# State-space attention layer followed by a top-two mixture-of-experts feed-forward

A Trainium2 kernel in raw Bass, and a series of changes to it. Each change is traced through the code, then its result is given.

The kernel runs two phases on five engine streams that are ordered only by hand-written semaphores. In the first phase, `batches` software-pipelines NB batches with lags of up to three: the input norm, the projection, a state scan chosen by a runtime flag, the output projection, the residual and second norm, and the router that scatters token numbers and weights into `table`. In the second phase, `tiles` walks NT tiles of 128 rows: Pool gathers rows, the tensor engine runs the expert matmuls, and Pool adds the weighted result into `out`. Buffers such as `x_in`, `xs` and `gate` come in pairs indexed by batch parity, while `state`, `stats`, `mv`, `var` and the PSUM tensors are shared by successive batches. `Chain` counts the vector engine's own links on one semaphore, so that a dependent vector instruction can wait for an earlier one.

## The inputs

The reference program's inputs, by name, type and shape:

~~~text
L0_attn_x: float32 [16, 512, 256]
L0_attn_W_in: float32 [768, 256]
L0_attn_W_out: float32 [256, 384]
L0_attn_A_log: float32 [384, 8]
L0_attn_B: float32 [384, 8]
L0_attn_C: float32 [384, 8]
L0_attn_ln_in_g: float32 [256]
L0_attn_ln_in_b: float32 [256]
L0_attn_ln_out_g: float32 [256]
L0_attn_ln_out_b: float32 [256]
L0_ffn_w1: float32 [8, 1024, 256]
L0_ffn_w2: float32 [8, 256, 512]
L0_ffn_router_w: float32 [8, 256]
~~~

## The kernel

This version passes the check below.

~~~python
from contextlib import ExitStack
import concourse.bass as bass
from concourse import mybir
F32 = mybir.dt.float32
BF16 = mybir.dt.bfloat16
I32 = mybir.dt.int32
U32 = mybir.dt.uint32
ALU = mybir.AluOpType
ACT = mybir.ActivationFunctionType
AX_X = mybir.AxisListType.X
P = 128
LN_EPS = 1e-5
CLIP = 5.0
TANH_CLIP = 0.9999092042625951
PAD_TOKEN = 1 << 20
def lagged(m, u, d, count, n=2):
    if isinstance(m, int) and not 0 <= n * m + u - d < count:
        return None
    return n * m + (u - d), (u - d) % n, m + (u - d) // n
def first(b, n):
    return isinstance(b, int) and b < n
def wait_apart(eng, held, met, *waits):
    ready = []
    for n, (sem, value) in enumerate(waits):
        if not isinstance(value, int):
            at = held.get((eng.engine, n)) or held.setdefault((eng.engine, n), eng.alloc_register(f"apart{n}"))
            eng.reg_mov(at, value)
            value = at
        ready.append((sem, value))
    eng.wait_ge(*met)
    for sem, value in ready:
        eng.wait_ge(sem, value)
class Chain:
    def __init__(self, eng, sem, per):
        self.eng, self.sem, self.per = eng, sem, per
    def begin(self, b):
        self.b, self.k = b, 0
    def link(self, ins):
        ins.then_inc(self.sem, 1)
        self.k += 1
        assert self.k <= self.per
    def wait(self):
        if not first(self.b, 1) or self.k:
            self.eng.wait_ge(self.sem, self.per * self.b + self.k)
    def step(self, ins):
        self.link(ins)
        self.wait()
    def wait_apart(self, held, met):
        wait_apart(self.eng, held, met, (self.sem, self.per * self.b + self.k))
    def end(self):
        assert self.k == self.per, (self.k, self.per)
def build(nc, x, w_in_t, w_out_t, a_log, b_in, c_out, g_in, bias_in, g_out, bias_out,
          w1_t, w2_t, router_t, out):
    NB, L, D = x.shape
    CT = L // P
    KD = D // P
    DI = w_in_t.shape[1] // 2
    NC = DI // P
    NS = a_log.shape[1]
    E, _, I2 = w1_t.shape
    I = I2 // 2
    KI = I // P
    T = NB * L
    TOP = 2
    NT = T * TOP // P + E
    REGION = T
    ROWS = E * REGION + P * E
    x_v = x.rearrange("b (c p) d -> b p c d", p=P)
    out_v = out.rearrange("b (c p) d -> b p c d", p=P)
    out_rows = out.rearrange("b l d -> (b l) d")
    r_rows = nc.dram_tensor("expert_input_rows", [T, D], F32).ap()
    r_v = r_rows.rearrange("(b c p) d -> b p c d", p=P, c=CT)
    table = nc.dram_tensor("slot_table", [ROWS, 2], I32).ap()
    with ExitStack() as ctx:
        def sb(name, shape, dt=F32):
            return ctx.enter_context(nc.sbuf_tensor(name, shape, dt))
        def psum(name):
            return ctx.enter_context(nc.psum_tensor(name, [P, 512], F32))
        def sem(name):
            return ctx.enter_context(nc.semaphore(name))
        w1 = sb("w1", [P, KD, E * I2])
        w2 = sb("w2", [P, KI, E * D])
        wi = sb("wi", [P, KD, 2 * DI])
        wo = sb("wo", [P, NC, D])
        rw = sb("rw", [P, KD, E])
        gout = sb("gout", [P, D])
        bout = sb("bout", [P, D])
        gin = sb("gin", [P, KD])
        bin_ = sb("bin", [P, KD])
        ident = sb("ident", [P, P])
        upper = sb("upper", [P, P], BF16)
        onesb = sb("onesb", [P, P], BF16)
        ones1 = sb("ones1", [P, 1])
        mhalf = sb("mhalf", [P, CT])
        iota8 = sb("iota8", [P, E])
        ids = sb("ids", [P, CT])
        alog = sb("alog", [P, NC, NS])
        bmat = sb("bmat", [P, NC, NS])
        cmat = sb("cmat", [P, NC, NS])
        dec = sb("dec", [P, NC, NS])
        ssm_t = sb("ssm_t", [P, NC, NS])
        ssm_u = sb("ssm_u", [P, NC, NS])
        wsum = sb("wsum", [P, NC])
        viol = sb("viol", [P, 1])
        general = sb("general", [1, 1], I32)
        pbias = sb("pbias", [P, 2 * NC])
        decay_row = sb("decay_row", [P, NC, L])
        x_in = [sb(f"x_in{i}", [P, CT, D]) for i in range(2)]
        x_res = [sb(f"x_res{i}", [P, CT, D]) for i in range(2)]
        xhat = sb("xhat", [P, CT, D])
        xhat_t = [sb(f"xhat_t{i}", [P, KD, L]) for i in range(2)]
        xs = [sb(f"xs{i}", [P, NC, L]) for i in range(2)]
        gate = [sb(f"gate{i}", [P, NC, L]) for i in range(2)]
        state = sb("state", [P, NC, L])
        o = [sb(f"o{i}", [P, CT, D]) for i in range(2)]
        r = [sb(f"r{i}", [P, CT, D]) for i in range(2)]
        r_t = sb("r_t", [P, KD, L])
        stats = sb("stats", [P, 3, CT, 6])
        mv = sb("mv", [P, 3, CT, 2])
        var = sb("var", [P, 3, CT])
        rstd = sb("rstd", [P, 3, CT])
        lg = sb("lg", [P, CT, E])
        mx = sb("mx", [P, CT])
        ex = sb("ex", [P, CT, E])
        den = sb("den", [P, CT])
        prob = sb("prob", [P, CT, E])
        top = sb("top", [P, CT, 8])
        top_i = sb("top_i", [P, CT, 8], U32)
        top_f = sb("top_f", [P, CT, TOP])
        hot = sb("hot", [P, TOP, CT, E])
        mask = sb("mask", [P, CT, E], BF16)
        before = sb("before", [P, CT + 1, E], BF16)
        slot_f = sb("slot_f", [P, CT, E])
        pick = sb("pick", [P, TOP, CT, E])
        slot_sum = sb("slot_sum", [P, TOP, CT])
        slot = [sb(f"slot{i}", [P, TOP, CT], U32) for i in range(2)]
        row = [sb(f"row{i}", [P, TOP, CT, 2], I32) for i in range(2)]
        cnt = sb("cnt", [P, E])
        n_e = sb("n_e", [1, E])
        step128 = sb("step128", [1, T // P])
        cmp_t = x_in[0][0:1, 0:2, :].rearrange("p c d -> p (c d)").rearrange("p (e n) -> p e n", e=E)
        tiles_e = sb("tiles_e", [1, E])
        ones8 = sb("ones8", [1, E])
        incl = sb("incl", [1, E])
        tile_no = sb("tile_no", [1, NT])
        past, past_t = (x_in[i][0:1, :, :].rearrange("p c d -> p (c d)")[:, 0:NT * (E - 1)]
                        .rearrange("p (n e) -> p n e", e=E - 1) for i in range(2))
        e_of = sb("e_of", [1, NT])
        start_of = sb("start_of", [1, NT])
        row_f = sb("row_f", [1, NT])
        tile_e = sb("tile_e", [1, NT], I32)
        tile_row = sb("tile_row", [1, NT], I32)
        tb = [sb(f"tb{i}", [P, 2], I32) for i in range(4)]
        xg_t = [xs[i][:, 0, 0:D].rearrange("p (k q) -> p k q", k=KD) for i in range(2)]
        act_s = [xs[i][:, 1, 0:I] for i in range(2)]
        act_y = [xs[i][:, 2, 0:I] for i in range(2)]
        y_t = [gate[i][:, 0, 0:I].rearrange("p (k q) -> p k q", k=KI) for i in range(2)]
        xg = [state[:, i, 0:D] for i in range(2)]
        y_out = [state[:, i, D:2 * D] for i in range(2)]
        pad_src = w1[:, 0, 0:ROWS // P * 2].bitcast(I32)
        PT = [psum("PT0"), psum("PT1")]
        PG = [psum("PG0"), psum("PG1")]
        PO = [psum("PO0"), psum("PO1")]
        PR = psum("PR")
        PM = psum("PM")
        m_logit = PM[:, 0:CT * E].rearrange("p (c e) -> p c e", e=E)
        m_rank = PM[:, 64:64 + (CT + 1) * E].rearrange("p (c e) -> p c e", e=E)
        m_bias = PM[:, 128:128 + 2 * NC]
        m_viol = PM[0:1, 140:141]
        s_const = sem("s_const")
        s_wload = sem("s_wload")
        s_x = [sem(f"s_x{i}") for i in range(2)]
        s_xr = [sem(f"s_xr{i}") for i in range(2)]
        s_out = [sem(f"s_out{i}") for i in range(2)]
        s_padset = sem("s_padset")
        s_pad = sem("s_pad")
        s_pool0 = sem("s_pool0")
        s_setup = sem("s_setup")
        s_exp0 = sem("s_exp0")
        s_bias_mm = sem("s_bias_mm")
        s_ready = sem("s_ready")
        s_biascopy = sem("s_biascopy")
        s_flag = sem("s_flag")
        s_a_dve = sem("s_a_dve")
        s_a_var = sem("s_a_var")
        s_a_rstd = sem("s_a_rstd")
        s_xhat = sem("s_xhat")
        s_tx = sem("s_tx")
        s_txc = sem("s_txc")
        s_proj = sem("s_proj")
        s_projc = sem("s_projc")
        s_clipped = sem("s_clipped")
        s_b_dve = sem("s_b_dve")
        s_z = sem("s_z")
        s_omm = sem("s_omm")
        s_o = sem("s_o")
        s_c_dve = sem("s_c_dve")
        s_c_var = sem("s_c_var")
        s_c_rstd = sem("s_c_rstd")
        s_resb = sem("s_resb")
        s_xnew = sem("s_xnew")
        s_r = sem("s_r")
        s_d_dve = sem("s_d_dve")
        s_tr = sem("s_tr")
        s_trc = sem("s_trc")
        s_logit = sem("s_logit")
        s_lg = sem("s_lg")
        s_ex = sem("s_ex")
        s_mask = sem("s_mask")
        s_rank = sem("s_rank")
        s_rankread = sem("s_rankread")
        s_slot = sem("s_slot")
        s_rows = [sem(f"s_rows{i}") for i in range(2)]
        s_tiles = sem("s_tiles")
        s_tile_tab = sem("s_tile_tab")
        s_tb = [sem(f"s_tb{i}") for i in range(4)]
        s_xgset = sem("s_xgset")
        s_xg = [sem(f"s_xg{i}") for i in range(2)]
        s_gt = sem("s_gt")
        s_gtc = sem("s_gtc")
        s_h = sem("s_h")
        s_silu = sem("s_silu")
        s_y = sem("s_y")
        s_yt = sem("s_yt")
        s_ytc = sem("s_ytc")
        s_mo = sem("s_mo")
        s_yout = sem("s_yout")
        s_add = [sem(f"s_add{i}") for i in range(2)]
        held = {}
        block = ctx.enter_context(nc.Block())
        PEEL, LAGS = 4, 3
        def batches(eng, step):
            for s in range(PEEL):
                step(s // 2, s % 2)
            with eng.Fori(PEEL // 2, NB // 2) as m:
                for u in range(2):
                    step(m, u)
            for s in range(NB, NB + LAGS):
                step(s // 2, s % 2)
        U = 4
        def tiles(eng, step, ahead=0):
            last = NT // U - (1 if ahead else 0)
            for s in range(U):
                step(0, s)
            with eng.Fori(1, last) as m:
                for u in range(U):
                    step(m, u)
            for s in range(U * last, NT + 1):
                step(s // U, s % U)
        def tile(m, u, d):
            at = lagged(m, u, d, NT, U)
            return at and (at[0], at[1] % 2, at[2] * (U // 2) + at[1] // 2, at[1], at[2])
        N_CONST = 12
        @block.sync
        def _(sp):
            def load_x(at):
                b, par, half = at
                if not first(b, 2):
                    sp.wait_ge(s_xhat, CT * (b - 1))
                sp.dma_start(x_in[par][:, :, :], x_v[b]).then_inc(s_x[par], 16)
            load_x((0, 0, 0))
            for dst, src in ((wi[:, :, :], w_in_t.rearrange("(k p) n -> p k n", p=P)),
                             (gin[:, :], g_in),
                             (bin_[:, :], bias_in),
                             (alog[:, :, :], a_log.rearrange("(c p) d -> p c d", p=P)),
                             (bmat[:, :, :], b_in.rearrange("(c p) d -> p c d", p=P)),
                             (cmat[:, :, :], c_out.rearrange("(c p) d -> p c d", p=P)),
                             (wo[:, :, :], w_out_t.rearrange("(c p) n -> p c n", p=P)),
                             (rw[:, :, :], router_t.rearrange("(k p) e -> p k e", p=P)),
                             (gout[:, :], g_out.partition_broadcast(P)),
                             (bout[:, :], bias_out.partition_broadcast(P))):
                sp.dma_start(dst, src).then_inc(s_const, 16)
            load_x((1, 1, 0))
            sp.wait_ge(s_padset, 1)
            sp.dma_start(table.rearrange("(p n) t -> p (n t)", p=P), pad_src).then_inc(s_pad, 16)
            sp.wait_ge(s_pad, 16)
            for e in range(E):
                sp.dma_start(w1[:, :, e * I2:(e + 1) * I2],
                             w1_t[e].rearrange("(k p) n -> p k n", p=P)).then_inc(s_wload, 16)
                sp.dma_start(w2[:, :, e * D:(e + 1) * D],
                             w2_t[e].rearrange("(k p) n -> p k n", p=P)).then_inc(s_wload, 16)
            def step(m, u):
                nxt = lagged(m, u, -2, NB)
                if nxt:
                    load_x(nxt)
                at = lagged(m, u, 1, NB)
                if at:
                    b, par, half = at
                    if not first(b, 2):
                        sp.wait_ge(s_out[par], 32 * half)
                    sp.dma_start(x_res[par][:, :, :], x_v[b]).then_inc(s_xr[par], 16)
                at = lagged(m, u, 2, NB)
                if at:
                    b, par, half = at
                    sp.wait_ge(s_xnew, CT * (b + 1))
                    sp.dma_start(out_v[b], x_res[par][:, :, :]).then_inc(s_out[par], 16)
                    sp.wait_ge(s_r, CT * (b + 1))
                    sp.dma_start(r_v[b], r[par][:, :, :]).then_inc(s_out[par], 16)
            for s in range(PEEL):
                step(s // 2, s % 2)
            with sp.Fori(PEEL // 2, NB // 2 - 1) as m:
                for u in range(2):
                    step(m, u)
            for s in range(NB - 2, NB + LAGS):
                step(s // 2, s % 2)
            sp.wait_ge(s_tiles, 2)
            for i in range(2):
                sp.wait_ge(s_rows[i], 16 * TOP * CT * NB // 2)
            def load_rows(j, i, uses):
                if not first(j, 4):
                    sp.wait_ge(s_add[i % 2], 16 * (2 * uses - 1 if i < 2 else 2 * uses))
                at = sp.value_load(tile_row[0:1, bass.ds(j, 1)], min_val=0, max_val=ROWS - P)
                sp.dma_start(tb[i][:, :], table[bass.ds(at, P), :]).then_inc(s_tb[i], 16)
            for j in range(4):
                load_rows(j, j, 0)
            with sp.Fori(1, NT // 4) as q:
                for i in range(4):
                    load_rows(4 * q + i, i, q)
            for i in range(2):
                sp.wait_ge(s_add[i], 16 * (NT // 2))
        @block.gpsimd
        def _(pool):
            for n, (t, v) in enumerate(((ident, 0.0), (upper, 0.0), (onesb, 1.0), (ones1, 1.0), (mhalf, -0.5),
                                        (decay_row, 1.0), (ones8, 1.0))):
                pool.memset(t[:], v).then_inc(s_pool0, 1)
            pool.memset(pad_src, 0).then_inc(s_pool0, 1)
            pool.memset(before[:], 0.0).then_inc(s_pool0, 1)
            pool.wait_ge(s_pool0, 9)
            pool.affine_select(out=ident[:], in_=ident[:], compare_op=ALU.not_equal, fill=1.0,
                               base=0, pattern=[[-1, P]], channel_multiplier=1).then_inc(s_pool0, 1)
            pool.affine_select(out=upper[:], in_=upper[:], compare_op=ALU.is_ge, fill=1.0,
                               base=0, pattern=[[-1, P]], channel_multiplier=1).then_inc(s_pool0, 1)
            pool.memset(pad_src.rearrange("p (n t) -> p n t", t=2)[:, :, 0], PAD_TOKEN).then_inc(s_padset, 1)
            pool.iota(iota8[:], pattern=[[1, E]], base=0, channel_multiplier=0,
                      allow_small_or_imprecise_dtypes=True).then_inc(s_pool0, 1)
            pool.iota(ids[:], pattern=[[P, CT]], base=0, channel_multiplier=1,
                      allow_small_or_imprecise_dtypes=True).then_inc(s_pool0, 1)
            pool.iota(cnt[:], pattern=[[REGION, E]], base=0, channel_multiplier=0,
                      allow_small_or_imprecise_dtypes=True).then_inc(s_pool0, 1)
            pool.iota(step128[:], pattern=[[P, T // P]], base=0, channel_multiplier=0,
                      allow_small_or_imprecise_dtypes=True).then_inc(s_pool0, 1)
            pool.iota(tile_no[:], pattern=[[1, NT]], base=0, channel_multiplier=0,
                      allow_small_or_imprecise_dtypes=True).then_inc(s_pool0, 1)
            pool.wait_ge(s_const, 160)
            def step(m, u):
                if at := lagged(m, u, 0, NB):
                    b, par, half = at
                    pool.wait_ge(s_a_var, b + 1)
                    pool.tensor_tensor(rstd[:, 0, :], var[:, 0, :], mhalf[:], ALU.pow).then_inc(s_a_rstd, 1)
                if at := lagged(m, u, 2, NB):
                    b, par, half = at
                    pool.wait_ge(s_xr[par], 16 * (half + 1))
                    for c in range(CT):
                        pool.tensor_tensor(x_res[par][:, c, :], x_res[par][:, c, :], bout[:],
                                           ALU.add).then_inc(s_resb, 1)
                    for n in range(2):
                        pool.wait_ge(s_c_var, 2 * b + n + 1)
                        pool.tensor_tensor(rstd[:, 1 + n, :], var[:, 1 + n, :], mhalf[:],
                                           ALU.pow).then_inc(s_c_rstd, 1)
                if at := lagged(m, u, 0, NB):
                    b, par, half = at
                    for c in range(NC):
                        wait_apart(pool, held, (s_const, 160), (s_projc, 2 * NC * b + c + 1))
                        pool.tensor_scalar(xs[par][:, c, :], xs[par][:, c, :], CLIP, -CLIP,
                                           ALU.min, ALU.max).then_inc(s_clipped, 1)
                    for c in range(NC):
                        wait_apart(pool, held, (s_const, 160), (s_projc, 2 * NC * b + NC + c + 1))
                        pool.tensor_scalar(gate[par][:, c, :], gate[par][:, c, :], TANH_CLIP, -TANH_CLIP,
                                           ALU.min, ALU.max).then_inc(s_clipped, 1)
                if at := lagged(m, u, 3, NB):
                    b, par, half = at
                    wait_apart(pool, held, (s_pad, 16), (s_slot, b + 1))
                    for k in range(TOP):
                        for c in range(CT):
                            pool.indirect_dma_start(
                                out=table, out_offset=bass.IndirectOffsetOnAxis(ap=slot[par][:, k, c:c + 1], axis=0),
                                in_=row[par][:, k, c, :], in_offset=None).then_inc(s_rows[par], 16)
            batches(pool, step)
            for i in range(2):
                pool.wait_ge(s_out[i], 32 * (NB // 2))
            for i in range(2):
                pool.memset(xg[i], 0.0).then_inc(s_xgset, 1)
            pool.wait_ge(s_xgset, 2)
            def gather(at):
                j, par, uses, i, tb_uses = at
                waits = [(s_tb[i], 16 * (tb_uses + 1))] + ([] if first(j, 2) else [(s_gt, j - 1)])
                wait_apart(pool, held, (s_pad, 16), *waits)
                pool.indirect_dma_start(
                    out=xg[par], out_offset=None, in_=r_rows,
                    in_offset=bass.IndirectOffsetOnAxis(ap=tb[i][:, 0:1].bitcast(U32), axis=0),
                    bounds_check=T - 1, oob_is_err=False).then_inc(s_xg[par], 16)
            def add(at):
                j, par, uses, i, tb_uses = at
                waits = [(s_yout, j + 1)] + ([] if first(j, 1) else [(s_add[1 - par], 16 * (uses + par))])
                wait_apart(pool, held, (s_pad, 16), *waits)
                pool.indirect_dma_start(
                    out=out_rows, out_offset=bass.IndirectOffsetOnAxis(ap=tb[i][:, 0:1].bitcast(U32), axis=0),
                    in_=y_out[par], in_offset=None,
                    bounds_check=T - 1, oob_is_err=False, compute_op=ALU.add).then_inc(s_add[par], 16)
            def tile_step(m, u):
                if at := tile(m, u, -2):
                    gather(at)
                if at := tile(m, u, 1):
                    add(at)
            for j in range(2):
                gather(tile(0, j, 0))
            tiles(pool, tile_step, ahead=2)
        @block.scalar
        def _(act):
            act.wait_ge(s_setup, 1)
            act.activation(ssm_u[:, :, :], ssm_t[:, :, :], ACT.Exp).then_inc(s_exp0, 1)
            act.wait_ge(s_bias_mm, 1)
            act.copy(pbias[:], m_bias).then_inc(s_biascopy, 1)
            act.wait_ge(s_biascopy, 1)
            def step(m, u):
                if at := lagged(m, u, 0, NB):
                    b, par, half = at
                    for k in range(KD):
                        act.wait_ge(s_tx, KD * b + k + 1)
                        if k == 0 and not first(b, 2):
                            act.wait_ge(s_proj, 2 * NC * (b - 1))
                        act.copy(xhat_t[par][:, k, :], PT[k][:, :]).then_inc(s_txc, 1)
                    for j in range(2 * NC):
                        act.wait_ge(s_proj, 2 * NC * b + j + 1)
                        if j == 0 and not first(b, 2):
                            act.wait_ge(s_omm, CT * (b - 1))
                        dst = xs[par] if j < NC else gate[par]
                        act.activation(dst[:, j % NC, :], PG[j % 2][:, :], ACT.Identity if j < NC else ACT.Tanh,
                                       bias=pbias[:, j:j + 1]).then_inc(s_projc, 1)
                if at := lagged(m, u, 3, NB):
                    b, par, half = at
                    for k in range(KD):
                        act.wait_ge(s_tr, KD * b + k + 1)
                        act.copy(r_t[:, k, :], PR[:, :]).then_inc(s_trc, 1)
                    act.wait_ge(s_lg, b + 1)
                    act.activation(ex[:, :, :], lg[:, :, :], ACT.Exp).then_inc(s_ex, 1)
            batches(act, step)
            def tile_step(m, u):
                if at := tile(m, u, 0):
                    j, par, _, _, _ = at
                    act.wait_ge(s_gt, j + 1)
                    act.copy(xg_t[par], PR[:, 0:D].rearrange("p (k q) -> p k q", k=KD)).then_inc(s_gtc, 1)
                    act.wait_ge(s_h, j + 1)
                    act.activation(act_s[par], [PT, PG][par][0][:, :], ACT.Silu).then_inc(s_silu, 1)
                if at := tile(m, u, 1):
                    j, par, uses, i, tb_uses = at
                    act.wait_ge(s_yt, j + 1)
                    act.copy(y_t[par], PO[1][:, :].rearrange("p (k q) -> p k q", k=KI)).then_inc(s_ytc, 1)
                    act.wait_ge(s_mo, j + 1)
                    if not first(j, 2):
                        act.wait_ge(s_add[par], 16 * uses)
                    act.wait_ge(s_tb[i], 16 * (tb_uses + 1))
                    act.activation(y_out[par], PO[0][:, 0:D], ACT.Copy,
                                   scale=tb[i][:, 1:2].bitcast(F32)).then_inc(s_yout, 1)
            tiles(act, tile_step)
        @block.vector
        def _(dve):
            setup = Chain(dve, s_setup, 15)
            setup.begin(0)
            dve.wait_ge(s_const, 160)
            setup.step(dve.tensor_scalar(ssm_t[:], alog[:], -5.0, 0.0, ALU.max, ALU.min))
            dve.wait_ge(s_exp0, 1)
            setup.step(dve.tensor_scalar(dec[:], ssm_u[:], -1.0, -2.0, ALU.mult, ALU.max))
            setup.step(dve.tensor_scalar(dec[:], dec[:], -0.01, 0.9, ALU.min, ALU.mult))
            setup.step(dve.tensor_tensor(ssm_t[:], bmat[:], cmat[:], ALU.mult))
            setup.step(dve.tensor_reduce(wsum[:], ssm_t[:], AX_X, ALU.add))
            setup.step(dve.tensor_scalar(wsum[:], wsum[:], 0.1, None, ALU.mult))
            dve.wait_ge(s_pool0, 16)
            for c in range(NC):
                ins = dve.tensor_scalar(decay_row[:, c, :], decay_row[:, c, :], dec[:, c, 0:1], None, ALU.mult)
            setup.step(ins)
            setup.step(dve.scalar_tensor_tensor(out=ssm_t[:], in0=bmat[:], scalar=-1.0, in1=bmat[:],
                                                op0=ALU.mult, op1=ALU.max))
            setup.step(dve.tensor_scalar(ssm_u[:], dec[:], 9.998, 9.998, ALU.mult, ALU.add))
            setup.step(dve.tensor_tensor(ssm_t[:], ssm_t[:], ssm_u[:], ALU.is_gt))
            setup.step(dve.tensor_tensor(ssm_u[:], dec[:], dec[:, :, 0:1].to_broadcast([P, NC, NS]), ALU.not_equal))
            setup.step(dve.tensor_tensor(ssm_t[:], ssm_t[:], ssm_u[:], ALU.add))
            setup.step(dve.tensor_reduce(viol[:], ssm_t[:].rearrange("p c d -> p (c d)"), AX_X, ALU.add))
            dve.wait_ge(s_bias_mm, 1)
            for k in range(KD):
                setup.step(dve.tensor_scalar(wi[:, k, :], wi[:, k, :], gin[:, k:k + 1], None, ALU.mult))
            setup.end()
            dve.wait_ge(s_ready, 1)
            dve.tensor_copy(general[:], m_viol).then_inc(s_flag, 1)
            dve.wait_ge(s_flag, 1)
            is_general = dve.value_load(general[0:1, 0:1], min_val=0, max_val=1 << 20)
            ch_a = Chain(dve, s_a_dve, 2 * CT)
            ch_b = Chain(dve, s_b_dve, 2 * NC)
            ch_c = Chain(dve, s_c_dve, 5 * CT)
            ch_d = Chain(dve, s_d_dve, 10 + 3 * CT)
            def norm_stats(ch, n, src):
                for c in range(CT):
                    ch.link(dve.bn_stats(stats[:, n, c, :], src[:, c, :]))
                ch.wait_apart(held, (s_const, 160))
                for c in range(CT):
                    ch.link(dve.bn_aggr(mv[:, n, c, :], stats[:, n, c, :]))
                ch.wait()
            def stage_a(at):
                b, par, half = at
                ch_a.begin(b)
                ch_a.wait()
                dve.wait_ge(s_x[par], 16 * (half + 1))
                norm_stats(ch_a, 0, x_in[par])
                dve.tensor_scalar(var[:, 0, :], mv[:, 0, :, 1], 1.0 + LN_EPS, LN_EPS * LN_EPS,
                                  ALU.mult, ALU.add).then_inc(s_a_var, 1)
                ch_a.end()
            def stage_a_apply(at):
                b, par, half = at
                dve.wait_ge(s_a_rstd, b + 1)
                if not first(b, 1):
                    dve.wait_ge(s_tx, KD * b)
                for c in range(CT):
                    dve.tensor_scalar(xhat[:, c, :], x_in[par][:, c, :], mv[:, 0, c, 0:1], rstd[:, 0, c:c + 1],
                                      ALU.subtract, ALU.mult).then_inc(s_xhat, 1)
            def general_scan(par):
                dve.memset(ssm_t[:], 0.0)
                dve.drain()
                with dve.Fori(0, L) as t:
                    dve.tensor_tensor(ssm_t[:], ssm_t[:], dec[:], ALU.mult)
                    dve.tensor_tensor(ssm_u[:], bmat[:], xs[par][:, :, bass.ds(t, 1)].to_broadcast([P, NC, NS]),
                                      ALU.mult)
                    dve.drain()
                    dve.scalar_tensor_tensor(out=ssm_t[:], in0=ssm_u[:], scalar=0.1, in1=ssm_t[:],
                                             op0=ALU.mult, op1=ALU.add)
                    dve.drain()
                    dve.tensor_scalar(ssm_t[:], ssm_t[:], CLIP, -CLIP, ALU.min, ALU.max)
                    dve.drain()
                    dve.tensor_tensor(ssm_u[:], ssm_t[:], cmat[:], ALU.mult)
                    dve.drain()
                    dve.tensor_reduce(state[:, :, bass.ds(t, 1)], ssm_u[:], AX_X, ALU.add)
                    dve.drain()
                for c in range(NC):
                    dve.tensor_scalar(state[:, c, :], state[:, c, :], CLIP, None, ALU.min)
                dve.drain()
            def linear_scan(par):
                for c in range(NC):
                    dve.tensor_tensor_scan(state[:, c, :], decay_row[:, c, :], xs[par][:, c, :], 0.0,
                                           ALU.mult, ALU.add)
                dve.drain()
                for c in range(NC):
                    dve.tensor_scalar(state[:, c, :], state[:, c, :], wsum[:, c:c + 1], CLIP, ALU.mult, ALU.min)
                dve.drain()
            def stage_b(at):
                b, par, half = at
                wait_apart(dve, held, (s_flag, 1), (s_clipped, 2 * NC * (b + 1)),
                           *([] if first(b, 1) else [(s_z, NC * b)]))
                with dve.If(is_general != 0):
                    general_scan(par)
                with dve.Else():
                    linear_scan(par)
                for c in range(NC):
                    dve.scalar_tensor_tensor(out=gate[par][:, c, :], in0=state[:, c, :], scalar=-CLIP,
                                             in1=gate[par][:, c, :], op0=ALU.max, op1=ALU.mult).then_inc(s_z, 1)
            def stage_b_out(at):
                b, par, half = at
                for h in range(2):
                    dve.wait_ge(s_omm, CT * b + (h + 1) * CT // 2)
                    dve.tensor_scalar(o[par][:, 2 * h:2 * h + 2, :],
                                      PO[h][:, :].rearrange("p (c d) -> p c d", d=D), CLIP, -CLIP,
                                      ALU.min, ALU.max).then_inc(s_o, 1)
            def stage_c(at):
                b, par, half = at
                ch_c.begin(b)
                ch_c.wait()
                dve.wait_ge(s_o, 2 * (b + 1))
                norm_stats(ch_c, 1, o[par])
                dve.tensor_scalar(var[:, 1, :], mv[:, 1, :, 1], LN_EPS, None, ALU.add).then_inc(s_c_var, 1)
                for c in range(CT):
                    ch_c.link(dve.scalar_tensor_tensor(out=o[par][:, c, :], in0=o[par][:, c, :],
                                                       scalar=mv[:, 1, c, 0:1], in1=gout[:],
                                                       op0=ALU.subtract, op1=ALU.mult))
                dve.wait_ge(s_c_rstd, 2 * b + 1)
                dve.wait_ge(s_resb, CT * (b + 1))
                ch_c.wait()
                for c in range(CT):
                    dve.scalar_tensor_tensor(out=x_res[par][:, c, :], in0=o[par][:, c, :],
                                             scalar=rstd[:, 1, c:c + 1], in1=x_res[par][:, c, :],
                                             op0=ALU.mult, op1=ALU.add).then_inc(s_xnew, 1)
                dve.wait_ge(s_xnew, CT * (b + 1))
                norm_stats(ch_c, 2, x_res[par])
                dve.tensor_scalar(var[:, 2, :], mv[:, 2, :, 1], LN_EPS, None, ALU.add).then_inc(s_c_var, 1)
                dve.wait_ge(s_c_rstd, 2 * b + 2)
                if not first(b, 2):
                    dve.wait_ge(s_out[par], 32 * half)
                    dve.wait_ge(s_tr, KD * (b - 1))
                for c in range(CT):
                    dve.tensor_scalar(r[par][:, c, :], x_res[par][:, c, :], mv[:, 2, c, 0:1],
                                      rstd[:, 2, c:c + 1], ALU.subtract, ALU.mult).then_inc(s_r, 1)
                ch_c.end()
            def stage_d(at):
                b, par, half = at
                ch = ch_d
                ch.begin(b)
                ch.wait()
                dve.wait_ge(s_logit, b + 1)
                ch.link(dve.tensor_reduce(mx[:], m_logit, AX_X, ALU.max))
                ch.wait()
                dve.tensor_tensor(lg[:], m_logit, mx[:].unsqueeze(2).to_broadcast([P, CT, E]),
                                  ALU.subtract).then_inc(s_lg, 1)
                dve.wait_ge(s_ex, b + 1)
                ch.link(dve.tensor_reduce(den[:], ex[:], AX_X, ALU.add))
                ch.wait()
                ch.link(dve.reciprocal(mx[:], den[:]))
                ch.wait()
                ch.link(dve.tensor_tensor(prob[:], ex[:], mx[:].unsqueeze(2).to_broadcast([P, CT, E]), ALU.mult))
                ch.wait_apart(held, (s_const, 160))
                for c in range(CT):
                    ch.link(dve.max(top[:, c, :], prob[:, c, :]))
                ch.wait_apart(held, (s_const, 160))
                for c in range(CT):
                    ch.link(dve.max_index(top_i[:, c, :], top[:, c, :], prob[:, c, :]))
                ch.wait()
                ch.link(dve.tensor_copy(top_f[:], top_i[:, :, 0:TOP]))
                ch.wait()
                for k in range(TOP):
                    ins = dve.tensor_tensor(hot[:, k, :, :], iota8[:].unsqueeze(1).to_broadcast([P, CT, E]),
                                            top_f[:, :, k:k + 1].to_broadcast([P, CT, E]), ALU.is_equal)
                ch.link(ins)
                ch.wait()
                ch.link(dve.tensor_tensor(mask[:], hot[:, 0, :, :], hot[:, 1, :, :], ALU.add))
                for c in range(CT):
                    ch.wait()
                    ins = dve.tensor_tensor(before[:, c + 1, :], before[:, c, :], mask[:, c, :], ALU.add)
                    if c < CT - 1:
                        ch.link(ins)
                ins.then_inc(s_mask, 1)
                dve.wait_ge(s_rank, b + 1)
                if not first(b, 1):
                    dve.wait_ge(s_rankread, b)
                ch.link(dve.tensor_tensor(slot_f[:], m_rank[:, 0:CT, :],
                                          cnt[:].unsqueeze(1).to_broadcast([P, CT, E]), ALU.add))
                ch.wait()
                dve.tensor_tensor(cnt[:], cnt[:], m_rank[:, CT, :], ALU.add).then_inc(s_rankread, 1)
                for k in range(TOP):
                    ins = dve.tensor_tensor(pick[:, k, :, :], hot[:, k, :, :], slot_f[:], ALU.mult)
                ch.link(ins)
                ch.wait()
                ch.link(dve.tensor_reduce(slot_sum[:], pick[:], AX_X, ALU.add))
                if not first(b, 2):
                    dve.wait_ge(s_rows[par], 16 * TOP * CT * half)
                ch.wait()
                dve.tensor_copy(slot[par][:], slot_sum[:])
                for k in range(TOP):
                    dve.tensor_copy(row[par][:, k, :, 0], ids[:])
                    ins = dve.tensor_copy(row[par][:, k, :, 1].bitcast(F32), top[:, :, k])
                ins.then_inc(s_slot, 1)
                ch.link(dve.tensor_scalar(ids[:], ids[:], float(L), None, ALU.add))
                ch.end()
            def step(m, u):
                a, b, c, d = (lagged(m, u, n, NB) for n in range(4))
                if a:
                    stage_a(a)
                    stage_a_apply(a)
                if b:
                    stage_b(b)
                if c:
                    stage_c(c)
                if b:
                    stage_b_out(b)
                if d:
                    stage_d(d)
            batches(dve, step)
            dve.wait_ge(s_rankread, NB)
            regions = iota8[0:1, :]
            t = s_tile_tab
            n = 0
            def chained(ins):
                nonlocal n
                ins.then_inc(t, 1)
                n += 1
                dve.wait_ge(t, n)
            chained(dve.tensor_scalar(n_e[:], regions, -float(REGION), None, ALU.mult))
            chained(dve.tensor_tensor(n_e[:], n_e[:], cnt[0:1, :], ALU.add))
            chained(dve.tensor_tensor(cmp_t, n_e[:].unsqueeze(2).to_broadcast([1, E, T // P]),
                                      step128[:].unsqueeze(1).to_broadcast([1, E, T // P]), ALU.is_gt))
            chained(dve.tensor_reduce(tiles_e[:], cmp_t, AX_X, ALU.add))
            chained(dve.tensor_tensor_scan(incl[:], ones8[:], tiles_e[:], 0.0, ALU.mult, ALU.add))
            chained(dve.tensor_tensor(past, tile_no[:].unsqueeze(2).to_broadcast([1, NT, E - 1]),
                                      incl[:, 0:E - 1].unsqueeze(1).to_broadcast([1, NT, E - 1]), ALU.is_ge))
            chained(dve.tensor_tensor(past_t, past,
                                      tiles_e[:, 0:E - 1].unsqueeze(1).to_broadcast([1, NT, E - 1]), ALU.mult))
            chained(dve.tensor_reduce(e_of[:], past, AX_X, ALU.add))
            chained(dve.tensor_reduce(start_of[:], past_t, AX_X, ALU.add))
            chained(dve.tensor_tensor(row_f[:], tile_no[:], start_of[:], ALU.subtract))
            chained(dve.tensor_scalar(row_f[:], row_f[:], float(P), None, ALU.mult))
            chained(dve.scalar_tensor_tensor(out=row_f[:], in0=e_of[:], scalar=float(REGION), in1=row_f[:],
                                             op0=ALU.mult, op1=ALU.add))
            dve.tensor_copy(tile_row[:], row_f[:]).then_inc(s_tiles, 1)
            dve.tensor_copy(tile_e[:], e_of[:]).then_inc(s_tiles, 1)
            def tile_step(m, u):
                if at := tile(m, u, 0):
                    j, par, _, _, _ = at
                    dve.wait_ge(s_silu, j + 1)
                    if not first(j, 2):
                        dve.wait_ge(s_yt, j - 1)
                    dve.tensor_tensor(act_y[par], [PT, PG][par][1][:, :], act_s[par], ALU.mult).then_inc(s_y, 1)
            tiles(dve, tile_step)
        @block.tensor
        def _(pe):
            pe.wait_ge(s_const, 160)
            pe.wait_ge(s_pool0, 16)
            for j in range(2 * NC):
                for k in range(KD):
                    ins = pe.matmul(m_bias[:, j:j + 1], wi[:, k, j * P:(j + 1) * P], bin_[:, k:k + 1],
                                    start=(k == 0), stop=(k == KD - 1))
            ins.then_inc(s_bias_mm, 1)
            pe.wait_ge(s_setup, 15)
            pe.wait_ge(s_biascopy, 1)
            pe.matmul(m_viol, viol[:], ones1[:], start=True, stop=True).then_inc(s_ready, 1)
            def step(m, u):
                if at := lagged(m, u, 0, NB):
                    b, par, half = at
                    for k in range(KD):
                        if k == 0:
                            pe.wait_ge(s_xhat, CT * (b + 1))
                        if not first(b, 1):
                            pe.wait_ge(s_txc, KD * (b - 1) + k + 1)
                        for c in range(CT):
                            ins = pe.transpose(PT[k][:, c * P:(c + 1) * P], xhat[:, c, k * P:(k + 1) * P], ident[:])
                        ins.then_inc(s_tx, 1)
                    pe.wait_ge(s_txc, KD * (b + 1))
                    for j in range(2 * NC):
                        if not (first(b, 1) and j < 2):
                            pe.wait_ge(s_projc, 2 * NC * b + j - 1)
                        for k in range(KD):
                            ins = pe.matmul(PG[j % 2][:, :], wi[:, k, j * P:(j + 1) * P], xhat_t[par][:, k, :],
                                            start=(k == 0), stop=(k == KD - 1))
                        ins.then_inc(s_proj, 1)
                if at := lagged(m, u, 3, NB):
                    b, par, half = at
                    pe.wait_ge(s_r, CT * (b + 1))
                    for k in range(KD):
                        if not first(b, 1) or k > 0:
                            pe.wait_ge(s_trc, KD * b + k)
                        for c in range(CT):
                            ins = pe.transpose(PR[:, c * P:(c + 1) * P], r[par][:, c, k * P:(k + 1) * P], ident[:])
                        ins.then_inc(s_tr, 1)
                    pe.wait_ge(s_trc, KD * (b + 1))
                    if not first(b, 1):
                        pe.wait_ge(s_rankread, b)
                    for c in range(CT):
                        for k in range(KD):
                            ins = pe.matmul(m_logit[:, c, :], r_t[:, k, c * P:(c + 1) * P], rw[:, k, :],
                                            start=(k == 0), stop=(k == KD - 1))
                    ins.then_inc(s_logit, 1)
                if at := lagged(m, u, 1, NB):
                    b, par, half = at
                    pe.wait_ge(s_z, NC * (b + 1))
                    if not first(b, 1):
                        pe.wait_ge(s_o, 2 * b)
                    for c in range(CT):
                        for k in range(NC):
                            ins = pe.matmul(PO[c // 2][:, (c % 2) * D:(c % 2 + 1) * D],
                                            gate[par][:, k, c * P:(c + 1) * P], wo[:, k, :],
                                            start=(k == 0), stop=(k == NC - 1))
                        ins.then_inc(s_omm, 1)
                if at := lagged(m, u, 3, NB):
                    b, par, half = at
                    pe.wait_ge(s_mask, b + 1)
                    pe.matmul(PM[:, 64:64 + (CT + 1) * E], onesb[:], before[:].rearrange("p c e -> p (c e)"),
                              start=True, stop=False)
                    pe.matmul(PM[:, 64:64 + CT * E], upper[:], mask[:].rearrange("p c e -> p (c e)"),
                              start=False, stop=True).then_inc(s_rank, 1)
            batches(pe, step)
            pe.wait_ge(s_wload, 16 * 2 * E)
            pe.wait_ge(s_tiles, 2)
            pe.wait_ge(s_rankread, NB)
            pe.wait_ge(s_projc, 2 * NC * NB)
            def gathered(at):
                j, par, uses, _, _ = at
                pe.wait_ge(s_xg[par], 16 * (uses + 1))
                if not first(j, 1):
                    pe.wait_ge(s_gtc, j)
                for k in range(KD):
                    ins = pe.transpose(PR[:, k * P:(k + 1) * P], xg[par][:, k * P:(k + 1) * P], ident[:])
                ins.then_inc(s_gt, 1)
            def hidden(at):
                j, par, _, _, _ = at
                e = pe.value_load(tile_e[0:1, bass.ds(j, 1)], min_val=0, max_val=E - 1)
                pe.wait_ge(s_gtc, j + 1)
                if not first(j, 2):
                    pe.wait_ge(s_y, j - 1)
                for h in range(2):
                    for k in range(KD):
                        ins = pe.matmul([PT, PG][par][h][:, :], xg_t[par][:, k, :],
                                        w1[:, k, bass.ds(e * I2 + h * I, I)],
                                        start=(k == 0), stop=(k == KD - 1))
                ins.then_inc(s_h, 1)
            def turned(at):
                j, par, _, _, _ = at
                pe.wait_ge(s_y, j + 1)
                if not first(j, 1):
                    pe.wait_ge(s_ytc, j)
                for k in range(KI):
                    ins = pe.transpose(PO[1][:, k * P:(k + 1) * P], act_y[par][:, k * P:(k + 1) * P], ident[:])
                ins.then_inc(s_yt, 1)
            def combined(at):
                j, par, _, _, _ = at
                e = pe.value_load(tile_e[0:1, bass.ds(j, 1)], min_val=0, max_val=E - 1)
                pe.wait_ge(s_ytc, j + 1)
                if not first(j, 1):
                    pe.wait_ge(s_yout, j)
                for k in range(KI):
                    ins = pe.matmul(PO[0][:, 0:D], y_t[par][:, k, :], w2[:, k, bass.ds(e * D, D)],
                                    start=(k == 0), stop=(k == KI - 1))
                ins.then_inc(s_mo, 1)
            def tile_step(m, u):
                now, last, nxt = (tile(m, u, n) for n in (0, 1, -1))
                if last:
                    turned(last)
                if now:
                    hidden(now)
                if nxt:
                    gathered(nxt)
                if last:
                    combined(last)
            gathered(tile(0, 0, 0))
            tiles(pe, tile_step, ahead=1)
def kernel(L0_attn_x, L0_attn_W_in, L0_attn_W_out, L0_attn_A_log, L0_attn_B, L0_attn_C, L0_attn_ln_in_g,
           L0_attn_ln_in_b, L0_attn_ln_out_g, L0_attn_ln_out_b, L0_ffn_w1, L0_ffn_w2, L0_ffn_router_w):
    import numpy as np
    import concourse.bacc as bacc
    from concourse.bass_utils import run_bass_kernel_spmd
    given = {
        "x": L0_attn_x,
        "w_in_t": np.transpose(L0_attn_W_in),
        "w_out_t": np.transpose(L0_attn_W_out),
        "a_log": L0_attn_A_log,
        "b_in": L0_attn_B,
        "c_out": L0_attn_C,
        "g_in": np.transpose(L0_attn_ln_in_g.reshape(-1, P)),
        "bias_in": np.transpose(L0_attn_ln_in_b.reshape(-1, P)),
        "g_out": L0_attn_ln_out_g,
        "bias_out": L0_attn_ln_out_b,
        "w1_t": np.transpose(L0_ffn_w1, (0, 2, 1)),
        "w2_t": np.transpose(L0_ffn_w2, (0, 2, 1)),
        "router_t": np.transpose(L0_ffn_router_w),
    }
    nc = bacc.Bacc("TRN2", target_bir_lowering=False, num_devices=1)
    arrays, args = {}, {}
    for name, a in given.items():
        arrays[name] = np.ascontiguousarray(a)
        args[name] = nc.dram_tensor(name, a.shape, mybir.dt.from_np(arrays[name].dtype), kind="ExternalInput").ap()
    out = nc.dram_tensor("out", L0_attn_x.shape, F32, kind="ExternalOutput").ap()
    build(nc, **args, out=out)
    got = run_bass_kernel_spmd(nc, [arrays], core_ids=[0])
    return got.results[0]["out"]
~~~

## The check

Each version is built for the chip and then run in the instruction-level simulator with its race detector on. The run must end, and the outputs must be finite and agree with the reference within bounds. A version can fail by a data race (a PSUM bank conflict among them), a semaphore race, a deadlock, NaN or inf, wrong values, a read of memory that it has not written, or a refusal by the build. The simulator fills memory that was never written with NaN and refuses most reads of bytes that still belong to an earlier tile.

## Change 1, to the kernel above

~~~diff
--- before.py
+++ after.py
@@ -542,8 +542,7 @@
                 dve.drain()
             def stage_b(at):
                 b, par, half = at
-                wait_apart(dve, held, (s_flag, 1), (s_clipped, 2 * NC * (b + 1)),
-                           *([] if first(b, 1) else [(s_z, NC * b)]))
+                wait_apart(dve, held, (s_flag, 1), (s_clipped, 2 * NC * (b + 1)))
                 with dve.If(is_general != 0):
                     general_scan(par)
                 with dve.Else():
~~~

The change drops the `s_z` wait for the previous batch from `stage_b`, leaving the `s_flag` and `s_clipped` waits before either scan. Two things are to be checked: whether the gate products of batch b-1 have finished reading `state` before a scan of batch b writes it, and whether the `s_clipped` count alone covers every clipped slice of `xs` and `gate` that `stage_b` reads.

`state` is written by `general_scan` or `linear_scan` and read by the NC `scalar_tensor_tensor` instructions that close `stage_b`, each adding one to `s_z`. The vector engine's `step` runs `stage_b_out(b)` after `stage_b(b)` for the same batch, so batch b-1 has passed through it before batch b scans. With h = 1 it waits for `s_omm` at CT * (b - 1) + 2 * CT // 2, which is CT * b. The tensor engine adds batch b-1's CT increments only behind `pe.wait_ge(s_z, NC * (b + 1))`, which for that batch means NC * b. Every gate product of batch b-1 has therefore completed, and batch 0 has no predecessor.

Pool adds one to `s_clipped` for each of NC slices of `xs` and then each of NC slices of `gate`, so 2 * NC a batch. The wait asks for `2 * NC * (b + 1)`, the total through batch b's last slice. The Trainium skill's GPSIMD page has each core finish its share before the next instruction and completion need all eight cores, so later clips cannot fill the count. All the slices are covered.

Verdict: it passes the check.

Result: the version passed the check.

## Change 2, on top of change 1

~~~diff
--- before.py
+++ after.py
@@ -40,11 +40,7 @@
         self.k += 1
         assert self.k <= self.per
     def wait(self):
-        if not first(self.b, 1) or self.k:
-            self.eng.wait_ge(self.sem, self.per * self.b + self.k)
-    def step(self, ins):
-        self.link(ins)
-        self.wait()
+        self.eng.wait_ge(self.sem, self.per * self.b + self.k)
     def wait_apart(self, held, met):
         wait_apart(self.eng, held, met, (self.sem, self.per * self.b + self.k))
     def end(self):
@@ -458,27 +454,33 @@
             setup = Chain(dve, s_setup, 15)
             setup.begin(0)
             dve.wait_ge(s_const, 160)
-            setup.step(dve.tensor_scalar(ssm_t[:], alog[:], -5.0, 0.0, ALU.max, ALU.min))
+            setup.link(dve.tensor_scalar(ssm_t[:], alog[:], -5.0, 0.0, ALU.max, ALU.min))
             dve.wait_ge(s_exp0, 1)
-            setup.step(dve.tensor_scalar(dec[:], ssm_u[:], -1.0, -2.0, ALU.mult, ALU.max))
-            setup.step(dve.tensor_scalar(dec[:], dec[:], -0.01, 0.9, ALU.min, ALU.mult))
-            setup.step(dve.tensor_tensor(ssm_t[:], bmat[:], cmat[:], ALU.mult))
-            setup.step(dve.tensor_reduce(wsum[:], ssm_t[:], AX_X, ALU.add))
-            setup.step(dve.tensor_scalar(wsum[:], wsum[:], 0.1, None, ALU.mult))
+            setup.link(dve.tensor_scalar(dec[:], ssm_u[:], -1.0, -2.0, ALU.mult, ALU.max))
+            setup.wait()
+            setup.link(dve.tensor_scalar(dec[:], dec[:], -0.01, 0.9, ALU.min, ALU.mult))
+            setup.link(dve.tensor_tensor(ssm_t[:], bmat[:], cmat[:], ALU.mult))
+            setup.wait()
+            setup.link(dve.tensor_reduce(wsum[:], ssm_t[:], AX_X, ALU.add))
+            setup.wait()
+            setup.link(dve.tensor_scalar(wsum[:], wsum[:], 0.1, None, ALU.mult))
             dve.wait_ge(s_pool0, 16)
             for c in range(NC):
                 ins = dve.tensor_scalar(decay_row[:, c, :], decay_row[:, c, :], dec[:, c, 0:1], None, ALU.mult)
-            setup.step(ins)
-            setup.step(dve.scalar_tensor_tensor(out=ssm_t[:], in0=bmat[:], scalar=-1.0, in1=bmat[:],
+            setup.link(ins)
+            setup.link(dve.scalar_tensor_tensor(out=ssm_t[:], in0=bmat[:], scalar=-1.0, in1=bmat[:],
                                                 op0=ALU.mult, op1=ALU.max))
-            setup.step(dve.tensor_scalar(ssm_u[:], dec[:], 9.998, 9.998, ALU.mult, ALU.add))
-            setup.step(dve.tensor_tensor(ssm_t[:], ssm_t[:], ssm_u[:], ALU.is_gt))
-            setup.step(dve.tensor_tensor(ssm_u[:], dec[:], dec[:, :, 0:1].to_broadcast([P, NC, NS]), ALU.not_equal))
-            setup.step(dve.tensor_tensor(ssm_t[:], ssm_t[:], ssm_u[:], ALU.add))
-            setup.step(dve.tensor_reduce(viol[:], ssm_t[:].rearrange("p c d -> p (c d)"), AX_X, ALU.add))
+            setup.link(dve.tensor_scalar(ssm_u[:], dec[:], 9.998, 9.998, ALU.mult, ALU.add))
+            setup.wait()
+            setup.link(dve.tensor_tensor(ssm_t[:], ssm_t[:], ssm_u[:], ALU.is_gt))
+            setup.link(dve.tensor_tensor(ssm_u[:], dec[:], dec[:, :, 0:1].to_broadcast([P, NC, NS]), ALU.not_equal))
+            setup.wait()
+            setup.link(dve.tensor_tensor(ssm_t[:], ssm_t[:], ssm_u[:], ALU.add))
+            setup.wait()
+            setup.link(dve.tensor_reduce(viol[:], ssm_t[:].rearrange("p c d -> p (c d)"), AX_X, ALU.add))
             dve.wait_ge(s_bias_mm, 1)
             for k in range(KD):
-                setup.step(dve.tensor_scalar(wi[:, k, :], wi[:, k, :], gin[:, k:k + 1], None, ALU.mult))
+                setup.link(dve.tensor_scalar(wi[:, k, :], wi[:, k, :], gin[:, k:k + 1], None, ALU.mult))
             setup.end()
             dve.wait_ge(s_ready, 1)
             dve.tensor_copy(general[:], m_viol).then_inc(s_flag, 1)
@@ -498,7 +500,6 @@
             def stage_a(at):
                 b, par, half = at
                 ch_a.begin(b)
-                ch_a.wait()
                 dve.wait_ge(s_x[par], 16 * (half + 1))
                 norm_stats(ch_a, 0, x_in[par])
                 dve.tensor_scalar(var[:, 0, :], mv[:, 0, :, 1], 1.0 + LN_EPS, LN_EPS * LN_EPS,
@@ -560,7 +561,6 @@
             def stage_c(at):
                 b, par, half = at
                 ch_c.begin(b)
-                ch_c.wait()
                 dve.wait_ge(s_o, 2 * (b + 1))
                 norm_stats(ch_c, 1, o[par])
                 dve.tensor_scalar(var[:, 1, :], mv[:, 1, :, 1], LN_EPS, None, ALU.add).then_inc(s_c_var, 1)
@@ -590,7 +590,6 @@
                 b, par, half = at
                 ch = ch_d
                 ch.begin(b)
-                ch.wait()
                 dve.wait_ge(s_logit, b + 1)
                 ch.link(dve.tensor_reduce(mx[:], m_logit, AX_X, ALU.max))
                 ch.wait()
@@ -704,7 +703,6 @@
                                     start=(k == 0), stop=(k == KD - 1))
             ins.then_inc(s_bias_mm, 1)
             pe.wait_ge(s_setup, 15)
-            pe.wait_ge(s_biascopy, 1)
             pe.matmul(m_viol, viol[:], ones1[:], start=True, stop=True).then_inc(s_ready, 1)
             def step(m, u):
                 if at := lagged(m, u, 0, NB):
@@ -736,7 +734,7 @@
                         ins.then_inc(s_tr, 1)
                     pe.wait_ge(s_trc, KD * (b + 1))
                     if not first(b, 1):
-                        pe.wait_ge(s_rankread, b)
+                        pe.wait_ge(s_lg, b)
                     for c in range(CT):
                         for k in range(KD):
                             ins = pe.matmul(m_logit[:, c, :], r_t[:, k, c * P:(c + 1) * P], rw[:, k, :],
~~~

The change thins `Chain` waits in the setup and stages, drops the tensor engine's `s_biascopy` wait, and replaces its `s_rankread` wait before the logits with `s_lg`. Two things are to be checked: whether the copy of `m_bias` is safe from the `m_viol` matmul in `PM`, and whether `s_lg` at b protects every read of batch b-1 that the `m_logit` matmuls could disturb.

`m_bias` and `m_viol` share `PM`, one 2 KiB bank. Directly in front of the `m_viol` matmul the wait for `s_setup` at 15 is left; the links behind that count wait for `s_exp0` and `s_bias_mm`, never for the scalar engine's copy. That place is open.

`s_lg` follows the reads of `m_logit`. `slot_f` and `cnt` read `m_rank` in the same bank later in `stage_d`. At step NB no new batch brings an `s_xhat` wait, and `stage_c` of batch NB-3 supplies `s_r` before `stage_d` of NB-4 runs, so the logits are unordered against those reads. That is open too.

An earlier fault is met first. `setup.wait()` at nine covers the write of `ssm_u`. Link ten, the `is_gt`, reads all of `ssm_u`; link eleven, the `not_equal`, overwrites it with no wait between, and issue order on the queue is not completion. The matmul needs all fifteen links, eleven among them, and every logit depends on vector work behind `s_flag`. The overwrite of `ssm_u` therefore races before either `PM` conflict can arise.

Verdict: it fails with a data race.

Result: the version failed with a data race.

~~~text
RaceCondition: Single-core race (core 0)
WRITE(ssm_u) without proper synchronization with prior op READ(ssm_u) which is DVE instruction #12, but this WRITE is only synchronized with DVE instructions through #11.
Prior Instruction I-1344 : DVE TensorTensor wait:S[s_setup]>=9 out=[dt.float32@ssm_t_set:[[24, 128], [1, 24]]] in=[dt.float32@ssm_t_set:[[24, 128], [1, 24]], dt.float32@ssm_u_set:[[24, 128], [1, 24]]] op=AluOpType.is_gt  update:S[s_setup]++1
Current Instruction I-1345 : DVE TensorTensor out=[dt.float32@ssm_u_set:[[24, 128], [1, 24]]] in=[dt.float32@dec_set:[[24, 128], [1, 24]], dt.float32@dec_set:[[24, 128], [8, 3], [0, 8]]] op=AluOpType.not_equal  update:S[s_setup]++1
~~~

## Change 3, to the kernel above

~~~diff
--- before.py
+++ after.py
@@ -561,7 +561,6 @@
             def stage_c(at):
                 b, par, half = at
                 ch_c.begin(b)
-                ch_c.wait()
                 dve.wait_ge(s_o, 2 * (b + 1))
                 norm_stats(ch_c, 1, o[par])
                 dve.tensor_scalar(var[:, 1, :], mv[:, 1, :, 1], LN_EPS, None, ALU.add).then_inc(s_c_var, 1)
~~~

The change removes the `ch_c.wait()` that opens `stage_c`, so each batch begins there with the `s_o` wait. Two things are to be checked: whether an earlier wait already covers all `s_c_dve` links of the previous batch, and whether every reader of the previous batch's `stats[:, 1]`, `mv[:, 1]` and `var[:, 1]` is done before `stage_c` rewrites them.

`ch_c` has `per` = 5 * CT, and the two pairs of chunks in `stage_b_out` make CT four, so 20 links a batch. The first `norm_stats` makes 8, the products with `gout` 4, and the second `norm_stats` 8. That last call ends in `ch.wait()` with k = 20, which for batch b-1 asks for 20 * (b - 1) + 20 = 20 * b. The removed line had k = 0 and asked for the same 20 * b; for batch 0, `Chain.wait` emits nothing at k = 0. Every link of the previous batch is already covered.

`stats[:, 1]` is read by `bn_aggr`, links 5 to 8. `mv[:, 1]` is read by the `gout` products, links 9 to 12, and by the `tensor_scalar` that writes `var[:, 1]` and increments `s_c_var`. Pool reads `var[:, 1]` behind that increment and adds to `s_c_rstd`. In batch b-1 the vector engine waits for `s_c_rstd` at 2 * (b - 1) + 1, so the `tensor_scalar` and Pool's read have both completed. All readers are done before `stage_c` rewrites these buffers.

Verdict: it passes the check.

Result: the version passed the check.

## Change 4, to the kernel above

~~~diff
--- before.py
+++ after.py
@@ -705,7 +705,6 @@
                                     start=(k == 0), stop=(k == KD - 1))
             ins.then_inc(s_bias_mm, 1)
             pe.wait_ge(s_setup, 15)
-            pe.wait_ge(s_biascopy, 1)
             pe.matmul(m_viol, viol[:], ones1[:], start=True, stop=True).then_inc(s_ready, 1)
             def step(m, u):
                 if at := lagged(m, u, 0, NB):
~~~

The change removes the tensor engine's `s_biascopy` wait before the `m_viol` matmul, leaving the `s_setup` wait in front of it. Two things are to be checked: whether the scalar engine's copy of `m_bias` into `pbias` is safe from the write of `m_viol` in `PM`, and whether the matmul's `start=True` leaves the values at `m_bias` intact until they are read.

`PM` is [P, 512] in fp32, one 2 KiB bank; `m_bias` starts at column 128 on all partitions and `m_viol` is column 140 on partition 0. The scalar engine's `act.copy(pbias[:], m_bias)` waits for `s_bias_mm` and signals `s_biascopy`. The matmul into `m_viol` is left with `pe.wait_ge(s_setup, 15)`. The vector links behind that count wait for `s_exp0`, which follows the scalar engine's first instruction, and for `s_bias_mm`, which precedes the copy. None of them waits for the copy itself, the scalar engine's second instruction. The tensor engine may thus write the bank in partitions 0-31 while the copy reads it. The Trainium skill's PSUM page says such accesses collide even at disjoint columns, and that a colliding read mostly returns wrong data.

As for `start=True`, the same page says that it clears written-bits over the bank and quadrant, not data. No later matmul accumulates onto `m_bias`, so the stored sums survive the flag. The unordered access to the bank remains, and it puts the values loaded into `pbias` at risk.

Verdict: it fails with a data race.

Result: the version failed with a data race.

~~~text
PsumBankConflict: PSUM bank conflict (core 0): PE WRITE(PM) and the earlier Activation READ(PM) both use PSUM bank 7, partitions 0-31, and nothing orders them: the earlier instruction is Activation instruction #2 and engine PE is only synchronized with Activation instructions through #1. Two engines may not access one 2048-byte PSUM bank within the same 32-partition quadrant at the same time, reads included and whether or not their bytes overlap (here partitions 0-127 on Activation and 0-0 on PE): the bank is one single-ported RAM per partition and the hardware does not arbitrate. On trn2 the NEFF runs to completion and NRT reports TRAINIUM_NC_ERROR_TYPE_PSUM_COLLISION (NRT_EXEC_COMPLETED_WITH_ERR, code 1004), a colliding read can return corrupted data and a colliding Activation or DVE write is mostly dropped; measured for every pairing of a PE write, an Activation read or write and a DVE read or write in one block, clean across quadrants and across banks. Order the two with a semaphore wait, or put them on different banks. (neuron-cc's scheduler fences such pairs, in a pass concourse does not run; Tile serializes the accesses to each PSUM bank.)
[cut]
~~~

## Change 5, to the kernel above

~~~diff
--- before.py
+++ after.py
@@ -468,17 +468,20 @@
             dve.wait_ge(s_pool0, 16)
             for c in range(NC):
                 ins = dve.tensor_scalar(decay_row[:, c, :], decay_row[:, c, :], dec[:, c, 0:1], None, ALU.mult)
-            setup.step(ins)
-            setup.step(dve.scalar_tensor_tensor(out=ssm_t[:], in0=bmat[:], scalar=-1.0, in1=bmat[:],
+            setup.link(ins)
+            setup.link(dve.scalar_tensor_tensor(out=ssm_t[:], in0=bmat[:], scalar=-1.0, in1=bmat[:],
                                                 op0=ALU.mult, op1=ALU.max))
-            setup.step(dve.tensor_scalar(ssm_u[:], dec[:], 9.998, 9.998, ALU.mult, ALU.add))
-            setup.step(dve.tensor_tensor(ssm_t[:], ssm_t[:], ssm_u[:], ALU.is_gt))
-            setup.step(dve.tensor_tensor(ssm_u[:], dec[:], dec[:, :, 0:1].to_broadcast([P, NC, NS]), ALU.not_equal))
-            setup.step(dve.tensor_tensor(ssm_t[:], ssm_t[:], ssm_u[:], ALU.add))
-            setup.step(dve.tensor_reduce(viol[:], ssm_t[:].rearrange("p c d -> p (c d)"), AX_X, ALU.add))
+            setup.link(dve.tensor_scalar(ssm_u[:], dec[:], 9.998, 9.998, ALU.mult, ALU.add))
+            setup.wait()
+            setup.link(dve.tensor_tensor(ssm_t[:], ssm_t[:], ssm_u[:], ALU.is_gt))
+            setup.link(dve.tensor_tensor(ssm_u[:], dec[:], dec[:, :, 0:1].to_broadcast([P, NC, NS]), ALU.not_equal))
+            setup.wait()
+            setup.link(dve.tensor_tensor(ssm_t[:], ssm_t[:], ssm_u[:], ALU.add))
+            setup.wait()
+            setup.link(dve.tensor_reduce(viol[:], ssm_t[:].rearrange("p c d -> p (c d)"), AX_X, ALU.add))
             dve.wait_ge(s_bias_mm, 1)
             for k in range(KD):
-                setup.step(dve.tensor_scalar(wi[:, k, :], wi[:, k, :], gin[:, k:k + 1], None, ALU.mult))
+                setup.link(dve.tensor_scalar(wi[:, k, :], wi[:, k, :], gin[:, k:k + 1], None, ALU.mult))
             setup.end()
             dve.wait_ge(s_ready, 1)
             dve.tensor_copy(general[:], m_viol).then_inc(s_flag, 1)
~~~

The change replaces `setup.step` with `setup.link` from the `decay_row` scaling onward, and keeps explicit waits at three points. Two things are to be checked: whether the `is_gt` comparison has finished with `ssm_u` before the `not_equal` comparison overwrites it, and whether the tensor engine's `s_setup` wait for 15 still covers `viol` and the scaled `wi`.

Six `setup.step` calls leave k at 6. The last `decay_row` scaling is link 7, the `scalar_tensor_tensor` into `ssm_t` link 8, and the `tensor_scalar` that writes `ssm_u` link 9. `setup.wait()` then asks for 9. Link 10, the `is_gt`, reads the whole of `ssm_u`; link 11, the `not_equal`, writes the whole of it. The next `setup.wait()` stands after link 11, so the write is ordered behind links 1 to 9 and not behind link 10. The Trainium skill's VectorE page calls the drain between two Vector instructions a start gap and not a fence for data, and no line between links 10 and 11 waits for link 10. The overwrite races with the read of `ssm_u`.

The count for the tensor engine is whole. `viol` is link 13 and the two scalings of `wi`, one per k in KD, are links 14 and 15. `setup.end()` asserts 15, and `pe.wait_ge(s_setup, 15)` passes only when every link has added its one. That covers `viol` and `wi`, yet it follows link 11 and cannot order it against link 10.

Verdict: it fails with a data race.

Result: the version failed with a data race.

~~~text
RaceCondition: Single-core race (core 0)
WRITE(ssm_u) without proper synchronization with prior op READ(ssm_u) which is DVE instruction #12, but this WRITE is only synchronized with DVE instructions through #11.
Prior Instruction I-1347 : DVE TensorTensor wait:S[s_setup]>=9 out=[dt.float32@ssm_t_set:[[24, 128], [1, 24]]] in=[dt.float32@ssm_t_set:[[24, 128], [1, 24]], dt.float32@ssm_u_set:[[24, 128], [1, 24]]] op=AluOpType.is_gt  update:S[s_setup]++1
Current Instruction I-1348 : DVE TensorTensor out=[dt.float32@ssm_u_set:[[24, 128], [1, 24]]] in=[dt.float32@dec_set:[[24, 128], [1, 24]], dt.float32@dec_set:[[24, 128], [8, 3], [0, 8]]] op=AluOpType.not_equal  update:S[s_setup]++1
~~~
